# A change to a kernel

A Trainium2 kernel in raw Bass. Each change is traced through the code before it is run; then its result is given, and at the end why.

## The inputs

From the reference program:

~~~python
kernel_name = 'mk_flamingo_gated_d1_seqx_r4_d19e44'
~~~

The reference program's inputs, by name, type and shape:

~~~text
x: float32 [4, 512, 256]
ctx_768: float32 [4, 1024, 192]
g_xattn: float32 [1]
g_ffn: float32 [1]
L0_xattn_Wq: float32 [256, 256]
L0_xattn_bq: float32 [256]
L0_xattn_Wk: float32 [192, 256]
L0_xattn_bk: float32 [256]
L0_xattn_Wv: float32 [192, 256]
L0_xattn_bv: float32 [256]
L0_xattn_Wo: float32 [256, 256]
L0_xattn_bo: float32 [256]
L0_ffn_norm_weight: float32 [256]
L0_ffn_router_w: float32 [8, 256]
L0_ffn_sw1: float32 [256, 1024]
L0_ffn_sb1: float32 [1024]
L0_ffn_sw2: float32 [1024, 256]
L0_ffn_sb2: float32 [256]
L0_ffn_ew1: float32 [8, 256, 1024]
L0_ffn_eb1: float32 [8, 1024]
L0_ffn_ew2: float32 [8, 1024, 256]
L0_ffn_eb2: float32 [8, 256]
~~~

## The kernel

This version passes the check below. Parts that the changes do not touch are left out, as marked.

~~~python
from contextlib import ExitStack
import concourse.bass as bass
from concourse import mybir
ALU = mybir.AluOpType
ACT = mybir.ActivationFunctionType
AX = mybir.AxisListType
F32 = mybir.dt.float32
F32R = mybir.dt.float32r
BF16 = mybir.dt.bfloat16
I32 = mybir.dt.int32
U32 = mybir.dt.uint32
P = 128
LN_EPS, RMS_EPS, TOP_EPS = 1e-5, 1e-8, 1e-6
Z_LOW, Z_HIGH = -88.7, 16.635533
# ... lines 15 to 22 stand in the diff
    _, NK, CK = ctx_kv.shape
    E, _, H = ew1.shape
    HEADS, DH = 16, 16
    PH = P // DH
    SCALE = float(DH) ** -0.5
    QT = NQ // P
    T = B * QT
    KT = NK // P
    KD = D // P
    CH = CK // 2
    HM = H // P
    GROUPS = HEADS // 4
# ... lines 35 to 38 left out
    S, R = "shared", "routed"
    CHUNKS = [(S, c) for c in range(AHEAD)] + [(R, j) for j in range(MAIN)] + [(S, c) for c in range(AHEAD, SHARED)]
    LATE = SLOTS - MAIN
    SETS = MAIN + 2
    def set_of(i):
        kind, c = CHUNKS[i]
        return c + 1 if kind == R else 0 if c < AHEAD else SETS - 1
    def last_of(s):
        return max(i for i in range(len(CHUNKS)) if set_of(i) == s)
    PASSES = ((0, 0), (0, 1), (1, 0))
    ROWS = 64 + len(PASSES) * DH
# ... lines 50 to 53 left out
    k_rows = nc.dram_tensor("k_rows", (B, 2, D, NK), F32).ap()
    q_rows = nc.dram_tensor("q_rows", (B, 2, D, NQ), F32).ap()
# ... lines 56 to 58 left out
    maxima = nc.dram_tensor("maxima", (B, HEADS // 2, P, 2 * NQ), F32).ap()
    b1_cols = nc.dram_tensor("b1_cols", (E + 1, P, HM), F32).ap()
    with ExitStack() as top:
        def sem(name):
            return top.enter_context(nc.semaphore(name))
        def sb(name, shape, dt=F32, scope=top):
            return scope.enter_context(nc.sbuf_tensor(name, shape, dt))
        x_sb = sb("x_sb", [P, T, D])
        normed = sb("normed", [P, T, D + 1])
        wo_p = [sb(f"wo_p{i}", [P, KD, D], F32R) for i in range(2)]
        ident = sb("ident", [P, P])
        before = sb("before", [P, P])
        ones = sb("ones", [P, P])
        bo_bc = sb("bo_bc", [P, D])
        tanh_g = sb("tanh_g", [P, 2])
        g_bc = sb("g_bc", [P, 2])
        rw_t = sb("rw_t", [P, KD, E])
        iota_e = sb("iota_e", [P, E])
# ... lines 77 to 83 stand in the diff
        half_neg = sb("half_neg", [P, QT])
        z_all = sb("z_all", [P, T, 2])
        e_all = sb("e_all", [P, 2, T])
        r_all = sb("r_all", [P, 2, T])
        dest = sb("dest", [P, 2, T], U32)
        flag = sb("flag", [1, 1], I32)
        one = ExitStack()
        k_stack = sb("k_stack", [P, HEADS // 2, NK], F32R, one)
        q_stack = sb("q_stack", [P, HEADS // 2, 2, NQ], F32R, one)
        v_sb = [sb(f"v{n}", [P, KT, HEADS, DH + 1], F32, one) for n in range(B)]
        qkv = ExitStack()
        ctx_raw = sb("ctx_raw", [P, KT, CK], F32, qkv)
        ctx_p = [sb(f"ctx_p{i}", [CH, 2, NK], F32R, qkv) for i in range(2)]
        xn_p = [sb(f"xn_p{i}", [P, KD, NQ], F32R, qkv) for i in range(2)]
        wq_p = [sb(f"wq_p{i}", [P, KD, D], F32R, qkv) for i in range(2)]
        wk_p = [sb(f"wk_p{i}", [CH, 2, D], F32R, qkv) for i in range(2)]
        wv_p = [sb(f"wv_p{i}", [CH, 2, D], F32R, qkv) for i in range(2)]
        bv_bc = sb("bv_bc", [P, 2, D], F32, qkv)
        qk_col = sb("qk_col", [P, 2 * KD], F32, qkv)
        bq_col, bk_col = qk_col[:, 0:KD], qk_col[:, KD:2 * KD]
        head_of = sb("head_of", [P, HEADS + PH], F32R, qkv)
        junk = sb("junk", [P, 512], BF16, qkv)
        v_ss = sb("v_ss", [P, B, KT // 2], F32, qkv)
        norm2 = sb("norm2", [HEADS, B, 3], I32, qkv)
        k_max = sb("k_max", [HEADS, B], F32, qkv)
        qk_max = sb("qk_max", [HEADS, B], F32, qkv)
        checks = sb("checks", [P, 2], F32, qkv)
        v_ok = sb("v_ok", [P, B, KT // 2], F32, qkv)
        raw = ExitStack()
        w_raw = sb("w_raw", [P, 4, 512], F32, raw)
        bias_rows = sb("bias_rows", [P, P], F32, raw)
        b1_all = sb("b1_all", [P, E + 1, HM], F32, raw)
        rw_rows = sb("rw_rows", [E, D], F32, raw)
        head_f = sb("head_f", [P, HEADS + PH], F32, raw)
# ... lines 118 to 128 left out
        on = [sb(f"on{i}", [P, HEADS, DH], F32, after_at) for i in range(2)]
# ... lines 130 to 167 left out
        set_0 = dict(raw=raw_0, w1=w1_p0, w2=w2_p0)
# ... lines 169 to 178 left out
        s_top = sb("s_top", [P, T, 2], F32, two)
        s_sum = sb("s_sum", [P, T], F32, two)
        w_top = sb("w_top", [P, T, 2], F32, two)
        x_in = [sb(f"x_in{i}", [P, 2, D + 1], F32, two) for i in range(2)]
        last_1 = ExitStack()
        y_all = [sb(f"y_all{i}", [P, T, D], F32, last_1) for i in range(2)]
        last_1.close()
        set_1 = dict(raw=[sb(f"w{i}_raw1", [P, 2048], F32, two) for i in (1, 2)],
                     w1=[sb(f"w1_p1{j}", [P, KD, H], F32R, two) for j in range(2)],
                     w2=[sb(f"w2_p1{j}", [P, HM, D], F32R, two) for j in range(2)])
        w1_raw = [w["raw"][0][:, :].rearrange("p (k h) -> p k h", k=KD) for w in (set_0, set_1)]
        w2_raw = [w["raw"][1][:, :].rearrange("p (k d) -> p k d", k=HM) for w in (set_0, set_1)]
# ... lines 191 to 195 left out
        loaded_x = [sem(f"loaded_x{n}") for n in range(B)]
        loaded_w = sem("loaded_w")
        loaded_bias = sem("loaded_bias")
        loaded_small = sem("loaded_small")
# ... lines 200 to 205 stand in the diff
        tanh_done = sem("tanh_done")
        dve_step = sem("dve_step")
        pool_step = sem("pool_step")
        stats_done = sem("stats_done")
        bo_added = sem("bo_added")
        rstd_done = sem("rstd_done")
# ... lines 212 to 214 left out
        act_read = sem("act_read")
# ... lines 216 to 260 left out
        combined = sem("combined")
# ... lines 262 to 278 left out
        TX, TC, Q, K, V, N = range(6)
        PREP = []
        for n in range(B + 1):
            if n < B:
                PREP += [(n, TC, i) for i in range(4)]
            if n:
                PREP += [(n - 1, Q, m) for m in range(KD)]
            if n < B:
                PREP += [(n, K, i) for i in range(KD)]
            if n:
# ... lines 289 to 296 stand in the diff
        def acts(f):
            return sum(kind in BY_ACT for _, kind, _ in PREP[:f + 1])
        def at(n, kind, j):
# ... lines 300 to 302 left out
        def stores(i, before_chunk):
            return sum(kind == R for k, (kind, _) in enumerate(CHUNKS) if k % 2 == i and k < before_chunk)
# ... lines 305 to 307 left out
        def norm_staged(n, which):
            return [STAGED.index((n, Q, m) if which == 2 else (n, K, 2 * which + m)) for m in range(KD)]
        def norm_of(s):
            n, kind, j = STAGED[s]
            return at(n, N, 2 if kind == Q else j // 2)
        T1, T2, T3, T4, T5, T6 = range(6)
        POST = ((T1, 0), (T1, 1), (T2, 0), (T1, 2), (T2, 1), (T3, 0), (T1, 3), (T2, 2),
                (T3, 1), (T2, 3), (T3, 2), (T3, 3), (T4, 0), (T4, 1), (T5, 0), (T5, 1), (T6, 0))
        EARLY = 12
        WS = GROUPS * KT
# ... lines 318 to 325 stand in the diff
            return 5 if i == AHEAD - 1 else 3
        MB = [(X, 0)]
        for at_e in range(len(CHUNKS) * EIGHTHS):
            MB += [(B - 1, i) for i, when in enumerate(LAST_AT) if when == at_e]
# ... lines 330 to 345 left out
        CHECKS = HEADS * B + P * B * KT // 2
# ... lines 347 to 350 left out
        def _(sp):
# ... lines 352 to 354 left out
            load(w_raw[0:CH, 1, :].rearrange("p (k n) -> p k n", k=2), wk.rearrange("(k p) n -> p k n", p=CH), loaded_w)
            load(w_raw[0:CH, 2, :].rearrange("p (k n) -> p k n", k=2), wv.rearrange("(k p) n -> p k n", p=CH), loaded_w)
            load(x_sb[:, 0:QT, :], x_t[0], loaded_x[0])
            load(w_raw[:, 0, :].rearrange("p (k n) -> p k n", k=KD), wq.rearrange("(k p) n -> p k n", p=P), loaded_w)
# ... lines 359 to 361 left out
            def write_rows(s):
                n, kind, j = STAGED[s]
                m, half = (j, 0) if kind == Q else (j % 2, j // 2)
                rows = (q_rows if kind == Q else k_rows)[n]
# ... lines 366 to 381 left out
            def next_stacks(n, h):
                sp.wait_ge(scores_done, 2 * KT * ((n - 1) * GROUPS + 2 * h + 2))
# ... lines 384 to 402 left out
            with sp.If(held < CHECKS):
                pair = 0
                for n in range(B):
                    for g in range(GROUPS):
                        if n >= 1 and g % 2 == 0:
                            sp.wait_ge(slow_scores, 2 * KT * ((n - 1) * GROUPS + g + 2))
# ... lines 409 to 417 left out
                for n in range(B):
                    for g in range(GROUPS):
                        for i in range(2):
                            if n or g:
                                sp.wait_ge(slow_logits, 2 * KT * (n * GROUPS + g))
# ... lines 423 to 439 left out
            def load_w2(s):
                m2 = sw2
                if 0 < s < SETS - 1:
                    e = sp.value_load(slot_e[0:1, s - 1:s], min_val=0, max_val=E - 1)
                    m2 = ew2[bass.ds(e, 1)].rearrange("e h d -> (e h) d")
                if s >= 2:
                    sp.wait_ge(w2_hi, s - 1)
                    sp.wait_ge(w2_lo, s - 1)
                sp.dma_start(w2_raw[s % 2], m2.rearrange("(k p) d -> p k d", p=P)).then_inc(raw2_in[s % 2], 16)
            def load_biases(s):
                c1, c2 = b1_cols[0], sb2.rearrange("(a n) -> a n", a=1)
                if 0 < s < SETS - 1:
# ... lines 452 to 454 left out
                if s >= 3:
                    sp.wait_ge(relu_done, HM // 2 * (last_of(s - 3) + 1))
                    sp.wait_ge(y_read, last_of(s - 3) + 1)
# ... lines 458 to 466 left out
            sp.wait_ge(scores_done, 2 * KT * (B * GROUPS - 2))
            load_w1(0)
            load_w2(0)
# ... lines 470 to 472 left out
            sp.wait_ge(slots_done, 1)
            load_w1(1)
            for e in range(E):
# ... lines 476 to 486 stand in the diff
                load_biases(j + 2)
                load_w2(j + 2)
                if j + 2 < MAIN:
# ... lines 490 to 492 left out
            for k in range(4):
                for c in range(2):
                    sp.dma_start(y_all[c][:, 4 * k:4 * k + 4, :],
# ... lines 496 to 498 left out
            with sp.If(used > MAIN):
# ... lines 500 to 512 left out
                sp.wait_ge(combined, T)
                for c in range(2):
                    load(y_all[c][:, :, :], y_late[c * B * NQ:(c + 1) * B * NQ].rearrange("(t p) d -> p t d", p=P), late_back)
                for t in range(T):
                    sp.wait_ge(late_combined, t + 1)
                    load(out_t[t], x_sb[:, t, :], stored)
            with sp.Else():
                for t in range(T):
                    sp.wait_ge(combined, t + 1)
                    if t >= 2 * AHEAD:
                        sp.wait_ge(y_read, AHEAD + MAIN + (t // 2 - AHEAD) + 1)
                    sp.dma_start(out_t[t], x_sb[:, t, :]).then_inc(stored, 16)
            sp.wait_ge(stored, 16 * T)
        @block.gpsimd
        def _(pool):
            count = [0]
            def step(ins):
# ... lines 530 to 547 stand in the diff
                step(nc.gpsimd.tensor_tensor(rt[:, :], rs[:, which, :], rs[:, which, :], ALU.mult))
                step(nc.gpsimd.tensor_tensor(rt[:, :], rt[:, :], ra[:, :], ALU.mult))
                step(nc.gpsimd.tensor_scalar(rt[:, :], rt[:, :], -0.5, 1.5, ALU.mult, ALU.add))
                return nc.gpsimd.tensor_tensor(rs[:, which, :], rs[:, which, :], rt[:, :], ALU.mult)
# ... lines 552 to 555 left out
            def norm_x(n):
                wait_stats()
                rsqrt(0, mv[:, 0, :, 1], LN_EPS).then_inc(rstd_done, 1)
                pool.wait_ge(rstd_done, rounds[0])
# ... lines 560 to 571 stand in the diff
            step(nc.gpsimd.memset(k_stack[32:64, :, :].bitcast(F32), 0.0))
            nc.gpsimd.memset(q_stack[64:P, :, 0, :].bitcast(F32), 0.0).then_inc(zeros_set, 1)
            pool.wait_ge(zeros_set, 1)
            step(nc.gpsimd.memset(before[:, :], 1.0))
            step(nc.gpsimd.affine_select(out=before[:, :], in_=before[:, :], compare_op=ALU.is_gt,
                                         fill=0.0, base=0, pattern=[[1, P]], channel_multiplier=-1))
            step(nc.gpsimd.memset(ones[:, :], 1.0))
            step(nc.gpsimd.iota(iota_e[:, :], pattern=[[1, E]], base=0, channel_multiplier=0,
                                allow_small_or_imprecise_dtypes=True))
            step(nc.gpsimd.iota(iota_s[:, :], pattern=[[1, SLOTS]], base=0, channel_multiplier=0,
                                allow_small_or_imprecise_dtypes=True))
            step(nc.gpsimd.iota(normed[:, :, D].bitcast(I32), pattern=[[P, T]], base=0, channel_multiplier=1))
            for v in v_sb:
                step(nc.gpsimd.memset(v[:, :, :, DH:DH + 1], 1.0))
# ... lines 586 to 589 left out
            step(nc.gpsimd.tensor_scalar(bo_bc[:, :], bo_bc[:, :], tanh_g[:, 0:1], None, ALU.mult))
            for n in range(B):
                pool.wait_ge(xn_done, n + 1)
                at_rows = x_sb[:, n * QT:(n + 1) * QT, :]
                nc.gpsimd.tensor_tensor(at_rows, at_rows, bo_bc[:, :].unsqueeze(1).to_broadcast([P, QT, D]),
                                        ALU.add).then_inc(bo_added, 1)
            pool.wait_ge(flag_done, 1)
            for k in range(2 * B * NQ // 1024):
                pool.dma_start(y_tok[1024 * k:1024 * (k + 1), :].rearrange("(p g r) d -> p g (r d)", p=64, g=HEADS // 2),
# ... lines 599 to 610 left out
            def w2_low(s):
                pool.wait_ge(w2_hi, s + 1)
                if s >= 2:
                    pool.wait_ge(y_done, last_of(s - 2) + 1)
                nc.gpsimd.tensor_tensor(w2_p[s % 2][1][:, :, :], w2_raw[s % 2],
                                        w2_p[s % 2][0][:, :, :].bitcast(F32), ALU.subtract).then_inc(w2_lo, 1)
# ... lines 617 to 642 left out
            with pool.If(used > MAIN):
# ... lines 644 to 652 left out
                for k in range(LATE):
                    pool.wait_ge(late_hi, 2 * (k + 1))
                    nc.gpsimd.tensor_tensor(w2_p[0][1][:, :, :], w2_raw[0], w2_p[0][0][:, :, :].bitcast(F32),
                                            ALU.subtract).then_inc(late_w2, 1)
# ... lines 657 to 664 left out
        def _(act):
# ... lines 666 to 668 left out
            for dst, src in ((bias_rows[nb:nb + KD, :], bq.rearrange("(k p) -> k p", p=P)),
                             (bias_rows[nb + KD:nb + 2 * KD, :], bk.rearrange("(k p) -> k p", p=P)),
# ... lines 671 to 674 left out
            for dst, src in ((bv_bc[:, 0, :], row(bv)), (bv_bc[:, 1, :], row(bv)), (bo_bc[:, :], row(bo)),
                             (g_bc[:, 0:1], row(g_xattn)), (g_bc[:, 1:2], row(g_ffn))):
                act.dma_start(dst, src).then_inc(loaded_small, 16)
# ... lines 678 to 680 left out
            for f, (n, kind, j) in enumerate(PREP):
                if kind == N:
# ... lines 683 to 685 left out
                if kind == TX:
                    last = nc.scalar.activation(xn_p[0][:, j, :], bank, ACT.Copy)
                elif kind == TC:
                    k, half = j % 2, j // 2
                    last = nc.scalar.activation(ctx_p[0][:, k, half * 512:half * 512 + 512],
                                                bank[0:CH, :], ACT.Copy)
                elif kind == V:
                    act.wait_ge(act_read, acts(f) - 1)
                    last = nc.scalar.activation(junk[:, :], bank, ACT.Square, accum_out=v_ss[:, n, j:j + 1])
                else:
# ... lines 696 to 701 stand in the diff
                        act.wait_ge(stage_out[s % DEEP], outs(s % DEEP, s))
                    nc.scalar.activation(stage_s[s % DEEP][:, :], bank, ACT.Square, bias=bias)
                    last = nc.scalar.activation(stage_p[s % DEEP][0][:, :], bank, ACT.Identity, bias=bias)
                    s += 1
                last.then_inc(act_read, 1)
                if (kind, j) == (TC, 3) and n + 1 < B:
                    act.dma_start(ctx_raw[:, :, :], ctx_t[n + 1]).then_inc(loaded_ctx, 16)
            act.wait_ge(loaded_small, 16 * 5)
            nc.scalar.activation(tanh_g[:, :], g_bc[:, :], ACT.Tanh).then_inc(tanh_done, 1)
            def w1_high(s):
                act.wait_ge(raw1_in[s % 2], 16 * (s // 2 + 1))
                if s >= 2:
                    act.wait_ge(h_done, HM // 2 * (last_of(s - 2) + 1))
                nc.scalar.activation(w1_p[s % 2][0][:, :, :], w1_raw[s % 2], ACT.Copy).then_inc(w1_hi, 1)
            def w2_high(s):
                act.wait_ge(raw2_in[s % 2], 16 * (s // 2 + 1))
                if s >= 2:
                    act.wait_ge(y_done, last_of(s - 2) + 1)
# ... lines 720 to 747 left out
            for i, (chunk, c) in enumerate(CHUNKS):
                s = set_of(i)
                act.wait_ge(biases_in[s % 3], 32 * (s // 3 + 1))
                for q in range(HM // 2):
# ... lines 752 to 757 left out
                                                    bias=b1_sb[s % 3][:, m:m + 1])
                    if chunk == S:
                        for m in (2 * q, 2 * q + 1):
# ... lines 761 to 767 stand in the diff
                    if q == 3 and i == AHEAD:
                        act.wait_ge(dest_done, B)
                        nc.scalar.activation(s_top[:, :, :], z_all[:, :, :], ACT.Exp, scale=-1.0).then_inc(exp_z, 1)
            used = act.value_load(n_used[0:1, 0:1], min_val=0, max_val=SLOTS)
            with act.If(used > MAIN):
                for k in range(LATE):
                    act.wait_ge(late_in, 80 * (k + 1))
                    for part, raw in ((w1_p[0][0], w1_raw[0]), (w2_p[0][0], w2_raw[0])):
                        nc.scalar.activation(part[:, :, :], raw, ACT.Copy).then_inc(late_hi, 1)
# ... lines 777 to 787 left out
        def _(dve):
            v = nc.vector
            count = [0]
            def step(ins):
                count[0] += 1
                ins.then_inc(dve_step, 1)
                return count[0]
            def settle():
                dve.wait_ge(dve_step, count[0])
            def split(hi, lo, src):
                step(v.tensor_copy(hi, src))
                settle()
                return v.tensor_tensor(lo, src, hi.bitcast(F32), ALU.subtract)
            fill = [0]
            def filled():
                if fill[0]:
                    dve.wait_ge(post_read, fill[0])
                fill[0] += 1
                dve.wait_ge(post_done, fill[0])
# ... lines 807 to 812 left out
            def ln_x_stats(n):
                dve.wait_ge(loaded_x[n], 16)
                for t in range(QT):
                    last = stats(0, n * QT + t, t)
                    if t < QT - 1:
                        step(last)
                last.then_inc(stats_done, 1)
                stat_rounds[0] += 1
            def ln_x(n):
                dve.wait_ge(rstd_done, stat_rounds[0])
# ... lines 823 to 856 left out
            def check():
# ... lines 858 to 868 left out
                v.tensor_reduce(checks[:, 1:2], v_ok[:, :, :], AX.XY, ALU.add).then_inc(checks_done, 1)
                dve.wait_ge(checks_sum, 1)
                v.tensor_reduce(checks[0:1, 0:1], mb[0:1, 0:2], AX.X, ALU.add).then_inc(checks_done, 1)
# ... lines 872 to 876 left out
            def post(n, i):
# ... lines 878 to 880 left out
                if kind == T1:
# ... lines 882 to 884 left out
                    v.tensor_tensor(on[t % 2][:, :, :], o4[:, :, 0:DH],
                                    r_sum[:, :].unsqueeze(2).to_broadcast([P, HEADS, DH]),
                                    ALU.mult).then_inc(post_read, 1)
                elif kind == T2:
                    src = bank[:, 0:KD * P].rearrange("p (k n) -> p k n", k=KD)
                    split(on_p[t % 2][0][:, :, :], on_p[t % 2][1][:, :, :], src).then_inc(post_read, 1)
                elif kind == T3:
                    dve.wait_ge(bo_added, n + 1)
                    v.scalar_tensor_tensor(x_sb[:, tile, :], bank[:, 0:D], tanh_g[:, 0:1],
                                           x_sb[:, tile, :], ALU.mult, ALU.add).then_inc(post_read, 1)
                    dve.wait_ge(post_read, fill[0])
# ... lines 896 to 904 left out
                elif kind == T5:
                    v.tensor_copy(logits[:, 2 * t:2 * t + 2, :],
                                  bank[:, 0:2 * E].rearrange("p (t e) -> p t e", t=2)).then_inc(post_read, 1)
                    if t == 1:
                        dve.wait_ge(post_read, fill[0])
# ... lines 910 to 912 left out
            def top_two(n):
                rows = slice(n * QT, (n + 1) * QT)
# ... lines 915 to 936 left out
            def places(n, bank):
                rows = slice(n * QT, (n + 1) * QT)
# ... lines 939 to 948 left out
                v.tensor_tensor(pos[:, :, :], bank[:, 0:QT * E].rearrange("p (t e) -> p t e", t=QT),
                                upto[:, 0:QT, :], ALU.add).then_inc(post_read, 1)
                dve.wait_ge(post_read, fill[0])
# ... lines 952 to 959 left out
                v.tensor_copy(dest[:, :, rows], dest_f[:, :, :]).then_inc(dest_done, 1)
            def slots():
# ... lines 962 to 971 left out
                for back in (1, 2, 4):
                    out_ = first[:, 1:E + 1] if back == 4 else dst[:, :]
                    step(v.tensor_copy(out_[:, 0:back], src[:, 0:back]))
                    step(v.tensor_tensor(out_[:, back:E], src[:, back:E], src[:, 0:E - back], ALU.add))
# ... lines 976 to 978 left out
                step(v.tensor_scalar(last_slot[:, :], first[:, E:E + 1], -1.0, None, ALU.add))
# ... lines 980 to 983 left out
                step(v.tensor_tensor(reached[:, :, :], slot_n[:, :].unsqueeze(2).to_broadcast(shape),
                                     first[:, 1:E].unsqueeze(1).to_broadcast(shape), ALU.is_ge))
                settle()
                step(v.tensor_reduce(slot_ef[:, :], reached[:, :, :], AX.X, ALU.add))
                settle()
                step(v.tensor_tensor(reached[:, :, :], reached[:, :, :],
                                     n_slots[:, 0:E - 1].unsqueeze(1).to_broadcast(shape), ALU.mult))
                settle()
                step(v.tensor_reduce(slot_1st[:, :], reached[:, :, :], AX.X, ALU.add))
                settle()
                step(v.tensor_copy(slot_e[:, :], slot_ef[:, :]))
                step(v.tensor_tensor(slot_n[:, :], slot_n[:, :], slot_1st[:, :], ALU.subtract))
                step(v.tensor_scalar(slot_ef[:, :], slot_ef[:, :], float(CAP), None, ALU.mult))
                settle()
                step(v.scalar_tensor_tensor(slot_n[:, :], slot_n[:, :], float(CHUNK), slot_ef[:, :], ALU.mult, ALU.add))
                settle()
                v.tensor_copy(slot_row[:, :], slot_n[:, :]).then_inc(slots_done, 1)
            def norm_mlp(n):
                dve.wait_ge(rstd_done, stat_rounds[0])
# ... lines 1003 to 1028 stand in the diff
            check()
            dve.wait_ge(tanh_done, 1)
            def heads_out(b, g):
                at = b * GROUPS + g
                dve.wait_ge(pv_done, (at + 1) * KT)
                v.tensor_copy(o_t[:, g, :], pv[:, :]).then_inc(pv_read, 1)
            def split_x(i):
# ... lines 1036 to 1041 left out
                src = bank[:, :].rearrange("p (k n) -> p k n", k=KD)
                split(xt_p[i % 2][0][:, :, :], xt_p[i % 2][1][:, :, :], src).then_inc(post_read, 1)
            def w1_low(s):
                dve.wait_ge(w1_hi, s + 1)
                v.tensor_tensor(w1_p[s % 2][1][:, :, :], w1_raw[s % 2],
                                w1_p[s % 2][0][:, :, :].bitcast(F32), ALU.subtract).then_inc(w1_lo, 1)
# ... lines 1048 to 1053 stand in the diff
                            norm_mlp(b - 1)
                        if b * WS + s == SPLIT_1 + 2:
# ... lines 1056 to 1063 stand in the diff
                    slow[0] += 1
                    ins.then_inc(slow_step, 1)
                    dve.wait_ge(slow_step, slow[0])
                slowly(v.memset(is_num[:, :, :], 1.0))
                u = 0
                for pair in range(B * GROUPS * 2):
# ... lines 1070 to 1073 left out
                    for kt in range(KT):
# ... lines 1075 to 1079 left out
                        slowly(v.tensor_scalar(clip[0][:, :, :], clip[0][:, :, :], SCALE, CLAMP, ALU.mult, ALU.min))
                        ins = v.tensor_tensor(high[i][:, :, :], high[i][:, :, :], clip[0][:, :, :], ALU.max)
                        if kt < KT - 1:
# ... lines 1083 to 1087 left out
                v.tensor_scalar(keep[:, 0:1], keep[:, 1:2], -1.0, 1.0, ALU.mult, ALU.add).then_inc(slow_num, 1)
                dve.wait_ge(slow_keep, 1)
                slowly(v.tensor_scalar(keep[:, 0:1], keep[:, 1:2], -1.0, 1.0, ALU.mult, ALU.add))
                for b in range(B):
                    for s in range(WS):
                        w = b * WS + s
                        for i in range(2):
                            u = 2 * w + i
                            if s % KT == 0:
                                dve.wait_ge(slow_max_in[i], 16 * (b * GROUPS + s // KT + 1))
# ... lines 1098 to 1104 left out
                            v.tensor_tensor(clip[i][:, :, :], clip[i][:, :, :], high[i][:, :, :],
                                            ALU.subtract).then_inc(slow_logits, 1)
# ... lines 1107 to 1126 left out
            def weights_of_two():
# ... lines 1128 to 1134 left out
                step(v.tensor_scalar(s_sum[:, :], s_sum[:, :], TOP_EPS, None, ALU.add))
# ... lines 1136 to 1138 left out
                step(v.scalar_tensor_tensor(w_top[:, :, :], w_top[:, :, :], tanh_g[:, 1:2],
                                            s_sum[:, :].unsqueeze(2).to_broadcast([P, T, 2]), ALU.mult, ALU.mult))
            def split_h(i, q):
# ... lines 1142 to 1144 left out
                if CHUNKS[i][0] == R:
                    last = split(hi, lo, h_f[f % 2][:, :, :])
                else:
                    last = v.tensor_tensor(lo, h_f[f % 2][:, :, :], hi.bitcast(F32), ALU.subtract)
                last.then_inc(h_split, 1)
            def read_y(i):
# ... lines 1151 to 1157 left out
                if chunk == R:
                    settle()
                    v.tensor_tensor(y_sb[i % 2][:, :, :], y, b2, ALU.add).then_inc(y_read, 1)
                else:
                    step(v.tensor_tensor(y_sb[i % 2][:, :, :], y, b2, ALU.add))
                    settle()
                    v.scalar_tensor_tensor(x_sb[:, 2 * c:2 * c + 2, :], y_sb[i % 2][:, :, :], tanh_g[:, 1:2],
                                           x_sb[:, 2 * c:2 * c + 2, :], ALU.mult, ALU.add).then_inc(y_read, 1)
                dve.wait_ge(y_read, i + 1)
# ... lines 1167 to 1178 stand in the diff
                step(v.tensor_scalar(zero_rows[:, t, D:D + 1].bitcast(I32), normed[:, t, D:D + 1].bitcast(I32),
                                     2 * B * NQ, None, ALU.add))
            tiles = 0
            for i in range(len(CHUNKS)):
                s = set_of(i)
                for q in range(EIGHTHS):
                    at_e = EIGHTHS * i + q
                    if at_e == LAST_NORM:
                        norm_mlp(B - 1)
                    for k, when in enumerate(LAST_AT):
                        if when == at_e:
                            post(B - 1, k)
                    if at_e == SLOTS_AT:
                        dve.wait_ge(dest_done, B)
                        slots()
                    if q == turn_at(i) and i + 1 < len(CHUNKS):
# ... lines 1195 to 1211 stand in the diff
                for k in range(LATE):
                    dve.wait_ge(late_in, 80 * (k + 1))
                    dve.wait_ge(late_hi, 2 * k + 1)
                    v.tensor_tensor(w1_p[0][1][:, :, :], w1_raw[0], w1_p[0][0][:, :, :].bitcast(F32),
                                    ALU.subtract).then_inc(late_w1, 1)
                    step(v.tensor_copy(y_row[0][:, :], x_in[0][:, :, D].bitcast(U32)))
                    dve.wait_ge(late_turned, k + 1)
                    split(xt_p[0][0][:, :, :], xt_p[0][1][:, :, :],
                          mb[:, :].rearrange("p (k n) -> p k n", k=KD)).then_inc(late_x, 1)
                    for q in range(HM // 2):
                        dve.wait_ge(late_relu, 4 * k + q + 1)
                        split(h_p[0][0][:, 2 * q:2 * q + 2, :], h_p[0][1][:, 2 * q:2 * q + 2, :],
                              h_f[q % 2][:, :, :]).then_inc(late_split, 1)
                    dve.wait_ge(late_y, k + 1)
                    v.tensor_tensor(y_sb[0][:, :, :], pv[:, :].rearrange("p (t n) -> p t n", t=2),
                                    b2_sb[0][:, :].unsqueeze(1).to_broadcast([P, 2, D]), ALU.add).then_inc(late_result, 1)
                dve.wait_ge(late_back, 32)
                for t in range(T):
                    step(v.scalar_tensor_tensor(x_sb[:, t, :], y_all[0][:, t, :], w_top[:, t, 0:1],
                                                x_sb[:, t, :], ALU.mult, ALU.add))
                    settle()
                    v.scalar_tensor_tensor(x_sb[:, t, :], y_all[1][:, t, :], w_top[:, t, 1:2],
                                           x_sb[:, t, :], ALU.mult, ALU.add).then_inc(late_combined, 1)
# ... lines 1235 to 1237 left out
        def _(pe):
            mm = nc.tensor.matmul
            def product(dst, lhs, rhs, parts=KD):
                todo = [(k, a, b) for k in range(parts) for a, b in PASSES]
                for i, (k, a, b) in enumerate(todo):
                    last = mm(dst, lhs(a, k), rhs(b, k), start=(i == 0), stop=(i == len(todo) - 1))
                return last
            fill = [0]
            def bank():
                fill[0] += 1
                last = fill[0] - (1 if fill[0] <= FIRST_X else 2)
                if last > 0 and fill[0] != FIRST_X + 1:
                    pe.wait_ge(post_read, last)
                return mb_bank(fill[0])
            def prep(f):
# ... lines 1253 to 1256 left out
                if kind == TX:
                    pe.wait_ge(xn_done, n + 1)
                    for t in range(QT):
                        last = nc.tensor.transpose(dst[:, t * P:(t + 1) * P],
                                                   normed[:, n * QT + t, j * P:(j + 1) * P], ident[:, :])
                elif kind == TC:
                    k, half = j % 2, j // 2
                    pe.wait_ge(loaded_ctx, 16 * (n + 1))
                    for t in range(4):
# ... lines 1266 to 1285 stand in the diff
                        last = mm(dst[0:HEADS, :], head_of[:, first_col:first_col + HEADS], stage_s[s % DEEP][:, :],
                                  start=(m == 0), stop=(m == KD - 1))
                last.then_inc(fill_done, 1)
            def post(n, i):
                kind, t = POST[i]
                dst = bank()
                if kind == T1:
                    pe.wait_ge(pv_read, GROUPS * (n + 1))
                    for g in range(GROUPS):
                        last = nc.tensor.transpose(dst[:, g * P:(g + 1) * P], o_t[:, g, t * P:(t + 1) * P], ident[:, :])
                elif kind == T2:
                    pe.wait_ge(post_read, after(n, T1, t))
                    o = on[t % 2][:, :, :].rearrange("p h d -> p (h d)")
                    for k in range(KD):
                        last = nc.tensor.transpose(dst[:, k * P:(k + 1) * P], o[:, k * P:(k + 1) * P], ident[:, :])
                elif kind == T3:
                    pe.wait_ge(post_read, after(n, T2, t))
                    last = product(dst[:, 0:D], lambda a, k: on_p[t % 2][a][:, k, :], lambda a, k: wo_p[a][:, k, :])
                elif kind == T4:
                    pe.wait_ge(normed_done, n + 1)
                    for u in range(2):
                        for k in range(KD):
                            at = (u * KD + k) * P
                            last = nc.tensor.transpose(dst[:, at:at + P],
                                                       normed[:, n * QT + 2 * t + u, k * P:(k + 1) * P], ident[:, :])
# ... lines 1311 to 1325 left out
            def slow_at(b, g, i, kt):
                pair = (b * GROUPS + g) * 2 + i
                return 1 + pair * (1 + 5 * KT - 1) + 1 + 5 * (kt - 1) + 1
            def scores(w):
                b, g, kt = w // WS, w % WS // KT, w % KT
# ... lines 1331 to 1339 left out
            def values(w):
                b, g, kt = w // WS, w % WS // KT, w % KT
# ... lines 1342 to 1345 left out
                for j in range(4):
                    last = mm(pv[32 * j:32 * j + DH + 1, :], v_sb[b][:, kt, 4 * g + j, :],
                              prob[w % 2][j // 2][:, j % 2, :], start=(kt == 0), stop=(kt == KT - 1))
                last.then_inc(pv_done, 1)
            pe.wait_ge(ident_set, 1)
            pe.wait_ge(loaded_bias, 80)
            nrows = HM * (E + 1) + 2 * KD
            nc.tensor.transpose(pv[:, 0:nrows], bias_rows[0:nrows, :], ident[0:nrows, 0:nrows])
# ... lines 1354 to 1360 stand in the diff
            pe.wait_ge(consts_set, 1)
            pe.wait_ge(checks_done, 1)
            mm(mb[0:1, 0:2], ones[:, 0:1], checks[:, :], start=True, stop=True).then_inc(checks_sum, 1)
            def turn_x(i):
# ... lines 1365 to 1370 left out
                for k in range(KD):
                    for t in range(2):
# ... lines 1373 to 1375 left out
                        last = nc.tensor.transpose(dst[:, at:at + P], src, ident[:, :])
# ... lines 1377 to 1509 left out
~~~

## The check

Each version is built for the chip and then run in the instruction-level simulator with its race detector on. The run must end, and the outputs must be finite and agree with the reference within bounds. A version can fail by a data race, a semaphore race, a deadlock, NaN or inf, wrong values, a read of memory that it has not written, or a refusal by the build. The simulator fills memory that was never written with NaN and refuses most reads of bytes that still belong to an earlier tile.

## Change 1, to the kernel above

~~~diff
--- before.py
+++ after.py
@@ -15,8 +15,8 @@
 CLAMP = 10000.0
 LOGIT_SAFE, V_SAFE = 40.0, 1e24
 MAIN = 21
-COMBINE_E = [13, 13, 14, 14, 15, 15]
-AHEAD = 6
+COMBINE_E = [14,15,16,17,18,19,20,21]
+AHEAD = 5
 def flamingo_block(nc, x, ctx_kv, g_xattn, g_ffn, wq, bq, wk, bk, wv, bv, wo, bo,
                    norm_w, router_w, sw1, sb1, sw2, sb2, ew1, eb1, ew2, eb2, out):
     B, NQ, D = x.shape
@@ -77,7 +77,7 @@
         iota_s = sb("iota_s", [P, SLOTS])
         stat6 = sb("stat6", [P, QT, 6])
         mv = sb("mv", [P, 2, QT, 2])
-        rs = sb("rs", [P, 4, QT])
+        rs = sb("rs", [P, 2, QT])
         ra = sb("ra", [P, QT])
         rt = sb("rt", [P, QT])
         ms = sb("ms", [P, QT])
@@ -200,6 +200,7 @@
         loaded_nw = sem("loaded_nw")
         loaded_ctx = sem("loaded_ctx")
         ident_set = sem("ident_set")
+        heads_set = sem("heads_set")
         consts_set = sem("consts_set")
         zeros_set = sem("zeros_set")
         w_split = sem("w_split")
@@ -289,8 +290,9 @@
                 PREP += [(n - 1, N, 2)]
             if n < B:
                 PREP += [(n, K, 2), (n, K, 3), (n, N, 0), (n, V, 0), (n, V, 1), (n, N, 1),
-                         (n, V, 2), (n, V, 3)] + [(n, TX, i) for i in range(KD)]
+                         (n, TX, 0), (n, V, 2), (n, TX, 1), (n, V, 3)]
         FILLS = len(PREP)
+        LN_AT, STATS_AT = (K, 2), (V, 3)
         STAGED = [(n, kind, j) for n, kind, j in PREP if kind in (Q, K)]
         STAGES = len(STAGED)
         BY_ACT = (TX, TC, Q, K, V)
@@ -318,8 +320,8 @@
         POST_AT = list(range(EARLY)) + [18, 19, 20, 21, 26]
         NORM_AT = 16
         X, EIGHTHS = "x", 8
-        LAST_AT = list(range(EARLY)) + [17, 18, 19, 20, 23]
-        LAST_NORM, SLOTS_AT = 14, 30
+        LAST_AT = list(range(EARLY)) + [16,17,18,19,22]
+        LAST_NORM, SLOTS_AT = 14, 23
         COMBINE_AT = [EIGHTHS * (AHEAD + MAIN) + k for k in COMBINE_E]
         W1_LOW_AT = 1
         def turn_at(i):
@@ -476,11 +478,11 @@
                 row = sp.value_load(pad_row[0:1, e:e + 1], min_val=0, max_val=E * CAP - CHUNK)
                 sp.dma_start(slot_x[bass.ds(row, CHUNK), :].rearrange("(t p) d -> p t d", p=P),
                              zero_rows[:, :, :]).then_inc(padded, 16)
-            load_w2(1)
             load_biases(1)
             sp.wait_ge(scattered, 16 * 2 * T)
             sp.wait_ge(padded, 16 * E)
             load_slot(0)
+            load_w2(1)
             load_slot(1)
             for j in range(MAIN):
                 load_w1(j + 2)
@@ -530,18 +532,6 @@
                 count[0] += 1
                 ins.then_inc(pool_step, 1)
                 pool.wait_ge(pool_step, count[0])
-            step(nc.gpsimd.memset(ident[:, :], 0.0))
-            step(nc.gpsimd.affine_select(out=ident[:, :], in_=ident[:, :], compare_op=ALU.not_equal,
-                                         fill=1.0, base=0, pattern=[[-1, P]], channel_multiplier=1))
-            step(nc.gpsimd.memset(head_f[:, :], 1.0))
-            step(nc.gpsimd.affine_select(out=head_f[:, :], in_=head_f[:, :], compare_op=ALU.is_ge,
-                                         fill=0.0, base=PH * DH, pattern=[[-DH, HEADS + PH]], channel_multiplier=1))
-            step(nc.gpsimd.affine_select(out=head_f[:, :], in_=head_f[:, :], compare_op=ALU.is_ge,
-                                         fill=0.0, base=DH - 1 - PH * DH, pattern=[[DH, HEADS + PH]],
-                                         channel_multiplier=-1))
-            step(nc.gpsimd.memset(half_neg[:, :], -0.5))
-            nc.gpsimd.tensor_copy(head_of[:, :], head_f[:, :]).then_inc(ident_set, 1)
-            pool.wait_ge(ident_set, 1)
             def rsqrt(which, src, eps):
                 step(nc.gpsimd.tensor_scalar(ra[:, :], src, eps, None, ALU.add))
                 step(nc.gpsimd.tensor_tensor(rs[:, which, :], ra[:, :], half_neg[:, :], ALU.pow))
@@ -560,12 +550,22 @@
             def norm_mlp(n):
                 wait_stats()
                 var = mv[:, 1, :, 1]
-                step(rsqrt(1, var, LN_EPS))
-                step(nc.gpsimd.tensor_tensor(ms[:, :], rs[:, 1, :], rs[:, 1, :], ALU.mult))
-                step(nc.gpsimd.tensor_tensor(ms[:, :], ms[:, :], var, ALU.mult))
-                step(rsqrt(2, ms[:, :], RMS_EPS))
-                nc.gpsimd.tensor_tensor(rs[:, 3, :], rs[:, 1, :], rs[:, 2, :], ALU.mult).then_inc(rstd_done, 1)
+                step(nc.gpsimd.tensor_scalar(ms[:, :], var, LN_EPS, RMS_EPS, ALU.add, ALU.mult))
+                step(nc.gpsimd.tensor_tensor(ms[:, :], ms[:, :], var, ALU.add))
+                rsqrt(1, ms[:, :], 0.0).then_inc(rstd_done, 1)
                 pool.wait_ge(rstd_done, rounds[0])
+            step(nc.gpsimd.memset(ident[:, :], 0.0))
+            nc.gpsimd.affine_select(out=ident[:, :], in_=ident[:, :], compare_op=ALU.not_equal,
+                                    fill=1.0, base=0, pattern=[[-1, P]], channel_multiplier=1).then_inc(ident_set, 1)
+            step(nc.gpsimd.memset(half_neg[:, :], -0.5))
+            step(nc.gpsimd.memset(head_f[:, :], 1.0))
+            step(nc.gpsimd.affine_select(out=head_f[:, :], in_=head_f[:, :], compare_op=ALU.is_ge,
+                                         fill=0.0, base=PH * DH, pattern=[[-DH, HEADS + PH]], channel_multiplier=1))
+            step(nc.gpsimd.affine_select(out=head_f[:, :], in_=head_f[:, :], compare_op=ALU.is_ge,
+                                         fill=0.0, base=DH - 1 - PH * DH, pattern=[[DH, HEADS + PH]],
+                                         channel_multiplier=-1))
+            nc.gpsimd.tensor_copy(head_of[:, :], head_f[:, :]).then_inc(heads_set, 1)
+            pool.wait_ge(heads_set, 1)
             norm_x(0)
             step(nc.gpsimd.memset(q_stack[0:64, :, 1, :].bitcast(F32), 0.0))
             step(nc.gpsimd.memset(q_stack[32:64, :, 0, :].bitcast(F32), 0.0))
@@ -696,6 +696,7 @@
                     bias = bq_col[:, j:j + 1] if kind == Q else bk_col[:, j % 2:j % 2 + 1]
                     if s == 0:
                         act.wait_ge(b1_out, 16)
+                        act.wait_ge(heads_set, 1)
                         act.wait_ge(w_split, 4)
                     if s >= DEEP:
                         act.wait_ge(fill_done, norm_of(s - DEEP) + 1)
@@ -761,7 +762,7 @@
                             last = nc.scalar.activation(h_p[i % 2][0][:, m, :], hps(f)[:, m % 2, :], ACT.Relu,
                                                         bias=b1_sb[s % 3][:, m:m + 1])
                     last.then_inc(relu_done, 1)
-                    if q == 1 and i == last_of(s) and s + 1 < SETS:
+                    if q == (3 if s == 0 else 1) and i == last_of(s) and s + 1 < SETS:
                         w1_high(s + 1)
                     if q == 2 and s > 0 and set_of(i - 1) != s:
                         w2_high(s)
@@ -1003,26 +1004,28 @@
                 dve.wait_ge(loaded_nw, 16)
                 for t in range(QT):
                     step(v.tensor_scalar(normed[:, n * QT + t, 0:D], x_sb[:, n * QT + t, :], mv[:, 1, t, 0:1],
-                                         rs[:, 3, t:t + 1], ALU.subtract, ALU.mult))
+                                         rs[:, 1, t:t + 1], ALU.subtract, ALU.mult))
                 settle()
                 at_rows = normed[:, n * QT:(n + 1) * QT, 0:D]
                 v.tensor_tensor(at_rows, at_rows, nw_bc[:, :].unsqueeze(1).to_broadcast([P, QT, D]),
                                 ALU.mult).then_inc(normed_done, 1)
-            dve.wait_ge(loaded_w, 64)
-            for i, (w, rows) in enumerate(((wq_p, P), (wk_p, CH), (wv_p, CH), (wo_p, P))):
-                raw = w_raw[0:rows, i, :].rearrange("p (k n) -> p k n", k=2)
-                split(w[0][:, :, :], w[1][:, :, :], raw).then_inc(w_split, 1)
-            ln_x_stats(0)
             dve.wait_ge(b1_read, 1)
             step(v.tensor_copy(b1_all[:, :, :], pv[:, 0:HM * (E + 1)].rearrange("p (s m) -> p s m", s=E + 1)))
             step(v.tensor_copy(qk_col[:, :], pv[:, HM * (E + 1):HM * (E + 1) + 2 * KD]))
             v.tensor_copy(rw_t[:, :, :], pv[:, P:P + KD * E].rearrange("p (k e) -> p k e", k=KD)
                           ).then_inc(b1_read, 1)
-            dve.wait_ge(loaded_small, 80)
             for f, (n, kind, j) in enumerate(PREP):
-                if (kind, j) == (TC, 2):
+                if (n, kind, j) == (0, V, 0):
+                    dve.wait_ge(loaded_small, 80)
+                if (n, kind, j) == (0, TC, 2):
+                    dve.wait_ge(loaded_w, 64)
+                    for i, w, rows in ((1, wk_p, CH), (2, wv_p, CH), (0, wq_p, P), (3, wo_p, P)):
+                        raw = w_raw[0:rows, i, :].rearrange("p (k n) -> p k n", k=2)
+                        split(w[0][:, :, :], w[1][:, :, :], raw).then_inc(w_split, 1)
+                    ln_x_stats(0)
+                if (kind, j) == LN_AT:
                     ln_x(n)
-                if n + 1 < B and (kind, j) == (V, 3):
+                if n + 1 < B and (kind, j) == STATS_AT:
                     ln_x_stats(n + 1)
                 prep(f)
             dve.wait_ge(consts_set, 1)
@@ -1048,6 +1051,8 @@
             def fast_attention():
                 for b in range(B):
                     for s in range(WS):
+                        if s % KT == KT - 1:
+                            heads_out(b, s // KT)
                         if (i := post_slot(b, s)) is not None:
                             post(b - 1, i)
                         if b >= 1 and s == NORM_AT:
@@ -1056,8 +1061,6 @@
                             w1_low(0)
                         if b * WS + s == B * WS - 1:
                             split_x(0)
-                        if s % KT == KT - 1:
-                            heads_out(b, s // KT)
             def general_attention():
                 slow = [0]
                 def slowly(ins):
@@ -1167,12 +1170,17 @@
             def combine(t):
                 dve.wait_ge(gathered[t // 4], 32)
                 for i in range(2):
-                    last = v.scalar_tensor_tensor(x_sb[:, t, :], y_all[i][:, t, :], w_top[:, t, i:i + 1],
-                                                  x_sb[:, t, :], ALU.mult, ALU.add)
-                    if i == 0:
-                        step(last)
-                        settle()
-                last.then_inc(combined, 1)
+                    if i == 1:
+                        dve.wait_ge(dve_step, count[0] - 1)
+                    for u in (t, t + 1):
+                        if (i, u) == (1, t + 1):
+                            dve.wait_ge(dve_step, count[0])
+                        last = v.scalar_tensor_tensor(x_sb[:, u, :], y_all[i][:, u, :], w_top[:, u, i:i + 1],
+                                                      x_sb[:, u, :], ALU.mult, ALU.add)
+                        if i == 0:
+                            step(last)
+                        else:
+                            last.then_inc(combined, 1)
             step(v.memset(zero_rows[:, :, :], 0.0))
             settle()
             for t in range(2):
@@ -1195,17 +1203,18 @@
                         split_x(i + 1)
                     if q < HM // 2:
                         split_h(i, q)
-                    if q == W1_LOW_AT and i == last_of(s) and s + 1 < SETS:
+                    if q == (7 if s == 0 else W1_LOW_AT) and i == last_of(s) and s + 1 < SETS:
                         w1_low(s + 1)
                     if i == AHEAD + 1 and q == 4:
                         weights_of_two()
                     for _ in range(COMBINE_AT.count(at_e)):
                         combine(tiles)
-                        tiles += 1
+                        tiles += 2
                 if i >= 1:
                     read_y(i - 1)
-            for t in range(tiles, T):
+            for t in range(tiles, T, 2):
                 combine(t)
+            dve.wait_ge(combined, T)
             read_y(len(CHUNKS) - 1)
             used = dve.value_load(n_used[0:1, 0:1], min_val=0, max_val=SLOTS)
             with dve.If(used > MAIN):
@@ -1266,20 +1275,24 @@
                         last = nc.tensor.transpose(dst[0:CH, t * P:(t + 1) * P],
                                                    ctx_raw[:, 4 * half + t, k * CH:(k + 1) * CH], ident[:, :])
                 elif kind == Q:
+                    pe.wait_ge(w_split, 3)
                     pe.wait_ge(dve_read, at(n, TX, KD - 1) + 1)
                     last = product(dst, lambda a, k: wq_p[a][:, k, j * P:(j + 1) * P], lambda a, k: xn_p[a][:, k, :])
                 elif kind == K:
                     m, half = j % 2, j // 2
+                    pe.wait_ge(w_split, 1)
                     pe.wait_ge(dve_read, at(n, TC, 2 * half + 1) + 1)
                     last = product(dst, lambda a, k: wk_p[a][:, k, m * P:(m + 1) * P],
                                    lambda a, k: ctx_p[a][:, k, half * 512:half * 512 + 512])
                 elif kind == V:
+                    pe.wait_ge(w_split, 2)
                     for u in range(2):
                         kt = 2 * j + u
                         last = product(dst[:, u * D:(u + 1) * D],
                                        lambda a, k: ctx_p[a][:, k, kt * P:(kt + 1) * P],
                                        lambda a, k: wv_p[a][:, k, :])
                 else:
+                    pe.wait_ge(heads_set, 1)
                     for m, s in enumerate(norm_staged(n, j)):
                         pe.wait_ge(act_read, acts(at(*STAGED[s])))
                         first_col = PH * (KD - 1 - m)
@@ -1354,7 +1367,6 @@
             for k in range(KD):
                 last = nc.tensor.transpose(pv[:, P + k * E:P + (k + 1) * E], rw_rows[:, k * P:(k + 1) * P], ident[0:E, 0:E])
             last.then_inc(b1_read, 1)
-            pe.wait_ge(w_split, 4)
             pe.wait_ge(b1_read, 2)
             for f in range(FILLS):
                 prep(f)
~~~

### Trace

1. Hunks in order.
- `AHEAD` 6→5, `COMBINE_E` of eight entries: chunk order, combine times.
- `rs` from four rows to two.
- New semaphore `heads_set`.
- `PREP`: TX moves between V fills; `LN_AT`, `STATS_AT`.
- `LAST_AT`, `SLOTS_AT` move earlier.
- SP: `load_w2(1)` after `load_slot(0)`.
- Pool: ident and head constants after the function definitions; `norm_mlp` fused.
- ACT: waits `heads_set`; `w1_high(1)` at q=3.
- DVE: weight splits inside the prep loop, `loaded_small` wait later, `heads_out` before `post`, `combine` in pairs, `w1_low(1)` at q=7, a wait on `combined`.
- PE: `w_split` waits per kind, `heads_set` in N.

2. Sizes. `for k in range(4)` loads `y_all` in fours, so T=16 and B=4 with QT=4. Shared chunks cover two tiles, so 8. CHUNKS is now 5+21+3=29, and was 6+21+2=29. Indices 0-4 are early shared, 5-25 routed, 26-28 late shared c=5,6,7. Sets stay 0..22. `last_of(0)`=4.

3. Do the pairs cover all tiles? `COMBINE_AT` is 208+14..21 = 222..229, below 232. Eight calls, `tiles += 2`, give t=0,2,..,14. The tail `range(16, 16, 2)` is empty. `gathered[t // 4]` is the same for t and t+1 when t is even.

4. Inside one combine: count c; i=0 steps u=t to c+1 and u=t+1 to c+2. `dve.wait_ge(dve_step, count[0] - 1)` waits c+1, so tile t's first add is done; `count[0]` waits c+2 before tile t+1's second add. All increments are DVE's own, in order; the Trainium skill states VectorE's queue is strict FIFO. `combined` rises for t, then t+1, as SP's `combined, t + 1` expects.

5. Do combine and `read_y` collide on `x_sb`? `read_y(26)`, tiles 10 and 11, runs after at_e 223 and ends with a wait on `y_read`; combine(10) is at 227. `read_y(27)`, tiles 12 and 13, runs after 231, so combine(12) at 228 comes first. Its second write increments only `combined`. Combine(14) at 229 then steps twice and waits for both, and `read_y` steps again and settles before its `x_sb` read; those later completions follow the tile 12 and 13 writes on the same queue. `read_y(28)` has `dve.wait_ge(combined, T)`. The adds commute, so values agree.

6. Does SP store too early? t=10 waits y_read 5+21+0+1=27, t=12 waits 28, t=14 waits 29. These are exactly `read_y(26)`, (27), (28). Tiles 0-9 get their shared add early. Order is right.

7. Can combine at 222 wait for ever? The last routed chunk is 25; `read_y(25)` runs at the end of chunk 26, at_e 215, before 222. The gather therefore does not need anything behind the wait. `y_all` overlays set 1; set 22 uses set 0, and the last set 1 use is chunk 25, whose result must be read before its store and the gather.

8. Fused norm. Old: rs1·rs2 = 1/sqrt(var + RMS_EPS(var+LN_EPS)). New `ms` is (var+LN_EPS)·RMS_EPS + var, then `rsqrt(1, ms, 0.0)`. Same value. Row 1 is the row `norm_mlp` on DVE reads, and every printed row index is 0 or 1. `half_neg` is stepped before `norm_x(0)`.

9. Constants. `ident` is signalled by `ident_set`, which PE awaits before its transposes. `head_of` has `heads_set`, awaited by PE in N. ACT's stages may reuse the closed `raw` scope holding `head_f`; at s=0 ACT waits `b1_out`, `heads_set` and `w_split` 4, so `head_f`, `b1_all` and `w_raw` are finished. Which buffers overlay there is partly in left-out lines.

10. Weight splits. The order wk, wv, wq, wo gives 1,2,3,4; PE waits 1 for K, 2 for V, 3 for Q. `wo_p` is used in T3; PE's N waits `act_read`, and ACT's first stage waited `w_split` 4, so PE is covered. DVE runs the splits before prep (0,TC,2); ACT's wait comes only at K(0,0), so no cycle. `loaded_small` at (0,V,0) precedes the first use of `bv_bc`; K uses `qk_col`, ordered through ACT's `b1_out` wait.

11. PREP order. (n,V,3) is now directly before (n+1,TC,0), which overwrites `ctx_p`. Is V still reading? ACT's copy needs the TC transposes in the bank, and those follow V's matmuls on PE; the Trainium skill says matmuls start and complete in program order. `ln_x(n)` at (K,2) precedes TX, where PE waits `xn_done`. Stats at (V,3) come after `ln_x(n)` waited `rstd_done`, so Pool's reads of `mv` are done.

12. `heads_out` before `post`. With KT=8 (two 512 halves, eight key tiles), the only slot with both is s=7. Post index 7 is (T2,2); the last T1 is index 6 at s=6, whose `post_done` DVE already awaited, so `o_t` may be overwritten. Could it deadlock? DVE now waits pv_done for s=7's values before reading post 7's bank. PE's post 8 needs post 7 read; a cycle needs PE to place post 8 before values(7). PE's loop and `post_slot` are left out, so this stays an open risk.

13. Later schedule. T6 is index 16 at at_e 22, and `slots()` at 23 waits `dest_done` B. T4 at 16 follows `norm_mlp` at 14. X turns at 3, 11, 19, 27 and 37; 19 already shared a slot with a post before. `load_w1(1)` follows `slots_done`, after all attention posts. Early shared chunks use tiles 0-9, which are normed before the last batch.

14. Set 1. ACT's `w1_high(1)` at chunk 4 q=3 needs `load_w1(1)`, issued after DVE chunk 2. DVE's `w1_low(1)` at at_e 39 follows `split_x(5)` at 37, and hidden work of chunk 5 needs that split anyway. `load_w2(1)` feeds `w2_high(1)` at chunk 5 q=2; SP reaches it after scatters and pads, whose printed sources do not need set 1.

15. Odd `AHEAD`: `x_in` and `y_row` slots are chosen in left-out lines. The printed `stores` uses chunk parity generically, and `xt_p`, `h_p` and `y_sb` go by i. A hard assumption that AHEAD is even cannot be seen.

16. Forecast: nothing in the printed lines fails. The riskiest new access is `read_y(27)` on tiles 12 and 13 after combine(12), closed by combine(14)'s `dve_step` waits and the settle in `read_y`. Behind it stand the possible cycle of step 12 and the parity of step 15, neither shown. A pass is expected.

Verdict before the run: it passes the check (chance of passing: 74 in 100).

### Result

The version passed the check.

## Why change 1 passed

A near version failed with a data race:

~~~text
RaceCondition: Single-core race (core 0)
WRITE(head_f) without proper synchronization with prior op READ(stage_p00) that updates stage_out0 to 16, but this WRITE only waited on stage_out0 >= 0. The prior op is SDMA packets on HWDGE queue of SP (qSPDynamicHW) engines 0,1,2,3,4,5,6,7,8,9,10,11,12,13,14,15 (#9 on engine 0).
Prior Instruction I-62 :  SP DMACopy wait:S[act_read]>=5 out=[dt.float32@k_rows_set:[[1024, 128], [1, 512]]] in=[dt.float32@stage_p00_set:[[512, 128], [1, 512]]] queue=qSPDynamicHW mode=Copy oob_is_err=True cce_op=AluOpType.bypass single_packet=False ant_dge_precooked=True  update:S[stage_out0]+=16
[cut]
~~~

From that version to this one (the hunks that bear on the fault; 13 others are left out):

~~~diff
--- before.py
+++ after.py
@@ -561,5 +559,4 @@
                                     fill=1.0, base=0, pattern=[[-1, P]], channel_multiplier=1).then_inc(ident_set, 1)
             step(nc.gpsimd.memset(half_neg[:, :], -0.5))
-            norm_x(0)
             step(nc.gpsimd.memset(head_f[:, :], 1.0))
             step(nc.gpsimd.affine_select(out=head_f[:, :], in_=head_f[:, :], compare_op=ALU.is_ge,
@@ -570,4 +567,5 @@
             nc.gpsimd.tensor_copy(head_of[:, :], head_f[:, :]).then_inc(heads_set, 1)
             pool.wait_ge(heads_set, 1)
+            norm_x(0)
             step(nc.gpsimd.memset(q_stack[0:64, :, 1, :].bitcast(F32), 0.0))
             step(nc.gpsimd.memset(q_stack[32:64, :, 0, :].bitcast(F32), 0.0))
@@ -699,4 +697,5 @@
                     if s == 0:
                         act.wait_ge(b1_out, 16)
+                        act.wait_ge(heads_set, 1)
                         act.wait_ge(w_split, 4)
                     if s >= DEEP:
~~~

The weakest place is memory shared by `head_f` and the staging tiles. `head_f` sits in the `raw` scope, and the near version's message shows a write to it meeting a read of `stage_p00`. How the tiles are overlaid is in left-out lines, so the overlap is read from the message.

In the near version Pool ran `norm_x(0)` before it built `head_f`. That call waits for statistics which DVE, in both versions printed in full above, produces only after all four weight splits; the near version's DVE lines are not shown. By then `w_split` stood at 4, so ACT could write its first stage. SP then copied it out: the named DMA waits `S[act_read]>=5`, the four TC copies plus the first K stage. Nothing made Pool's `head_f` writes come first.

The passing version adds `act.wait_ge(heads_set, 1)` at `s == 0`. `heads_set` rises with the `head_of` copy, the last reader of `head_f`, so every ACT stage write, and the DMA behind it, follows. `norm_x(0)` also moves after that copy; no run of the move alone, without the ACT wait, is shown. Before change 1, `ident_set` rose only after `head_of`, and PE's start waited for it, which covered the stages too.

The rule, from the message: a write to shared bytes must be ordered with the other tile's read of them.

On a chip. No chip run of this version is shown, and a pass in the simulator leaves that open.

The trace in hindsight. The forecast was right. Step 9 decided it: it asked whether the stages reuse the bytes of `head_f` and closed that with ACT's `heads_set` wait at `s == 0`, which is the line the near version lacked. Step 9 rested on a left-out overlay, which the message now supports. Step 12 left a possible PE and DVE cycle open, and step 15 the parity of `AHEAD`; both depend on left-out lines, and the pass settles them for the tested run. Step 10's ordering of `qk_col` through `b1_out` also rests on lines not printed. The chosen riskiest access, `read_y(27)` after combine(12), was a different one from the near version's fault.

To carry over. When a semaphore is split so that consumers start earlier, check each scratch tile the old signal also covered, and find the wait that keeps later tiles in the same bytes behind its last read.
